# Layer 1: rescheduling of the next group's front units (turns, convolutions, backs) and of where the tensor engine waits for them inside a step

A Trainium2 kernel in raw Bass, reviewed for correctness before it was run.

## The reference

~~~python
import numpy as np
import jax
import jax.numpy as jnp
def _softmax(x, axis=-1):
    return jax.nn.softmax(x, axis=axis)
def _gelu(x):
    return jax.nn.gelu(x, approximate=True)
def _silu(x):
    return jax.nn.silu(x)
def _sigmoid(x):
    return jax.nn.sigmoid(x)
def _layernorm(x, axis=-1, eps=1e-5):
    m = jnp.mean(x, axis=axis, keepdims=True)
    v = jnp.var(x, axis=axis, keepdims=True)
    return (x - m) / jnp.sqrt(v + eps)
def _scatter_add(tgt, idx, src, axis=0):
    return tgt.at[idx].add(src)
def _segment_sum(src, seg, n):
    return jax.ops.segment_sum(src, seg, n)
kernel_name = 'mk_conv_seq_d2_conv_nchw96_679cf8'
def setup_inputs(seed: int = 0):
    np.random.seed(seed)
    _w = jnp.asarray
    def _rec_inputs():
        import jax
        import jax.numpy as jnp
        _gk = jax.random.key(seed)
        x = 7.572e-06 + 1 * jax.random.normal(jax.random.fold_in(_gk, 1), (32, 96, 56, 56), jnp.float32)
        return x
    x = _rec_inputs()
    def _L0_conv_setup():
        import jax, jax.numpy as jnp
        import numpy as np
        LN_EPS = 1e-05
        key = jax.random.key(seed)
        ks = jax.random.split(key, 8)
        dim, B, H, W = (96, 32, 56, 56)
        return {'x': jax.random.normal(ks[0], (B, dim, H, W), jnp.float32), 'conv_w': jax.random.normal(ks[1], (dim, 1, 7, 7), jnp.float32) * 0.05, 'conv_b': jax.random.normal(ks[2], (dim,), jnp.float32) * 0.05, 'ln_g': jnp.ones((dim,), jnp.float32), 'ln_b': jnp.zeros((dim,), jnp.float32), 'w1': jax.random.normal(ks[3], (dim, 4 * dim), jnp.float32) * 0.05, 'b1': jax.random.normal(ks[4], (4 * dim,), jnp.float32) * 0.05, 'w2': jax.random.normal(ks[5], (4 * dim, dim), jnp.float32) * 0.05, 'b2': jax.random.normal(ks[6], (dim,), jnp.float32) * 0.05, 'layer_scale': jnp.ones((dim, 1, 1), jnp.float32)}
    _L0_conv_all = _L0_conv_setup()
    _L0_conv_in = {k: v for k, v in _L0_conv_all.items() if k in ('conv_w', 'conv_b', 'ln_g', 'ln_b', 'w1', 'b1', 'w2', 'b2', 'layer_scale', )}
    del _L0_conv_all
    def _L1_conv_setup():
        import jax, jax.numpy as jnp
        import numpy as np
        B_SZ, D, H, W = (32, 96, 64, 64)
        N = 4
        R = 6
        K = 5
        EPS = 1e-09
        LOG_EPS = float(np.log(EPS))
        def _forward(x, conv_w, conv_b, x_proj_w, dt_w, dt_b, A_logs, Ds):
            B, C, h, w = x.shape
            L = h * w
            x = jax.lax.conv_general_dilated(x, conv_w, window_strides=(1, 1), padding=((K // 2, K // 2), (K // 2, K // 2)), dimension_numbers=('NCHW', 'OIHW', 'NCHW'), feature_group_count=C)
            x = x + conv_b[None, :, None, None]
            x = jax.nn.silu(x)
            xs = x.reshape(B, C, L)
            x_dbl = jnp.einsum('kd,bdl->bkl', x_proj_w, xs)
            dts, Bs, Cs = (x_dbl[:, :R], x_dbl[:, R:R + N], x_dbl[:, R + N:])
            delta = jax.nn.softplus(jnp.einsum('dr,brl->bdl', dt_w, dts) + dt_b[None, :, None])
            A = -jnp.exp(A_logs)
            log_dA = jnp.maximum(delta[:, :, None, :] * A[None, :, :, None], LOG_EPS)
            P = jnp.exp(jnp.cumsum(log_dA, axis=-1))
            dB_u = delta[:, :, None, :] * Bs[:, None, :, :] * xs[:, :, None, :]
            hs = P * jnp.cumsum(dB_u / jnp.maximum(P, EPS), axis=-1)
            y = jnp.einsum('bdnl,bnl->bdl', hs, Cs) + xs * Ds[None, :, None]
            return y.reshape(B, C, h, w)
        key = jax.random.key(seed)
        ks = jax.random.split(key, 8)
        x = jax.random.normal(ks[0], (B_SZ, D, H, W), dtype=jnp.float32)
        conv_w = jax.random.normal(ks[1], (D, 1, K, K), dtype=jnp.float32) * (1.0 / K)
        conv_b = jax.random.normal(ks[2], (D,), dtype=jnp.float32) * 0.02
        x_proj_w = jax.random.normal(ks[3], (R + 2 * N, D), dtype=jnp.float32) * D ** (-0.5)
        dt_w = jax.random.uniform(ks[4], (D, R), dtype=jnp.float32, minval=-R ** (-0.5), maxval=R ** (-0.5))
        dt = jnp.exp(jax.random.uniform(ks[5], (D,), dtype=jnp.float32) * (np.log(0.1) - np.log(0.001)) + np.log(0.001))
        dt = jnp.clip(dt, 0.0001, None)
        dt_b = dt + jnp.log(-jnp.expm1(-dt))
        A_logs = jnp.log(jnp.broadcast_to(jnp.arange(1, N + 1, dtype=jnp.float32), (D, N)))
        Ds = jnp.ones((D,), dtype=jnp.float32)
        return {'x': x, 'conv_w': conv_w, 'conv_b': conv_b, 'x_proj_w': x_proj_w, 'dt_w': dt_w, 'dt_b': dt_b, 'A_logs': A_logs, 'Ds': Ds}
    _L1_conv_all = _L1_conv_setup()
    _L1_conv_in = {k: v for k, v in _L1_conv_all.items() if k in ('conv_w', 'conv_b', 'x_proj_w', 'dt_w', 'dt_b', 'A_logs', 'Ds', )}
    del _L1_conv_all
    return {
        "x": x,
        "L0_conv_conv_w": _L0_conv_in["conv_w"],
        "L0_conv_conv_b": _L0_conv_in["conv_b"],
        "L0_conv_ln_g": _L0_conv_in["ln_g"],
        "L0_conv_ln_b": _L0_conv_in["ln_b"],
        "L0_conv_w1": _L0_conv_in["w1"],
        "L0_conv_b1": _L0_conv_in["b1"],
        "L0_conv_w2": _L0_conv_in["w2"],
        "L0_conv_b2": _L0_conv_in["b2"],
        "L0_conv_layer_scale": _L0_conv_in["layer_scale"],
        "L1_conv_conv_w": _L1_conv_in["conv_w"],
        "L1_conv_conv_b": _L1_conv_in["conv_b"],
        "L1_conv_x_proj_w": _L1_conv_in["x_proj_w"],
        "L1_conv_dt_w": _L1_conv_in["dt_w"],
        "L1_conv_dt_b": _L1_conv_in["dt_b"],
        "L1_conv_A_logs": _L1_conv_in["A_logs"],
        "L1_conv_Ds": _L1_conv_in["Ds"],
    }
def reference(x, L0_conv_conv_w, L0_conv_conv_b, L0_conv_ln_g, L0_conv_ln_b, L0_conv_w1, L0_conv_b1, L0_conv_w2, L0_conv_b2, L0_conv_layer_scale, L1_conv_conv_w, L1_conv_conv_b, L1_conv_x_proj_w, L1_conv_dt_w, L1_conv_dt_b, L1_conv_A_logs, L1_conv_Ds):
    import jax
    import jax.numpy as jnp
    def _L0_conv_ref(x, conv_w, conv_b, ln_g, ln_b, w1, b1, w2, b2, layer_scale):
        import jax, jax.numpy as jnp
        import numpy as np
        LN_EPS = 1e-05
        dim = x.shape[1]
        h = jax.lax.conv_general_dilated(x, conv_w, window_strides=(1, 1), padding=((3, 3), (3, 3)), dimension_numbers=('NCHW', 'OIHW', 'NCHW'), feature_group_count=dim)
        h = h + conv_b[None, :, None, None]
        h = jnp.transpose(h, (0, 2, 3, 1))
        mu = jnp.mean(h, axis=-1, keepdims=True)
        var = jnp.var(h, axis=-1, keepdims=True)
        h = (h - mu) * jax.lax.rsqrt(var + LN_EPS) * ln_g + ln_b
        h = jax.nn.gelu(jnp.einsum('bhwc,cf->bhwf', h, w1) + b1, approximate=False)
        h = jnp.einsum('bhwf,fc->bhwc', h, w2) + b2
        h = jnp.transpose(h, (0, 3, 1, 2)) * layer_scale[None]
        return h + x
    def _L1_conv_ref(x, conv_w, conv_b, x_proj_w, dt_w, dt_b, A_logs, Ds):
        import jax, jax.numpy as jnp
        import numpy as np
        B_SZ, D, H, W = (32, 96, 64, 64)
        N = 4
        R = 6
        K = 5
        EPS = 1e-09
        LOG_EPS = float(np.log(EPS))
        def _forward(x, conv_w, conv_b, x_proj_w, dt_w, dt_b, A_logs, Ds):
            B, C, h, w = x.shape
            L = h * w
            x = jax.lax.conv_general_dilated(x, conv_w, window_strides=(1, 1), padding=((K // 2, K // 2), (K // 2, K // 2)), dimension_numbers=('NCHW', 'OIHW', 'NCHW'), feature_group_count=C)
            x = x + conv_b[None, :, None, None]
            x = jax.nn.silu(x)
            xs = x.reshape(B, C, L)
            x_dbl = jnp.einsum('kd,bdl->bkl', x_proj_w, xs)
            dts, Bs, Cs = (x_dbl[:, :R], x_dbl[:, R:R + N], x_dbl[:, R + N:])
            delta = jax.nn.softplus(jnp.einsum('dr,brl->bdl', dt_w, dts) + dt_b[None, :, None])
            A = -jnp.exp(A_logs)
            log_dA = jnp.maximum(delta[:, :, None, :] * A[None, :, :, None], LOG_EPS)
            P = jnp.exp(jnp.cumsum(log_dA, axis=-1))
            dB_u = delta[:, :, None, :] * Bs[:, None, :, :] * xs[:, :, None, :]
            hs = P * jnp.cumsum(dB_u / jnp.maximum(P, EPS), axis=-1)
            y = jnp.einsum('bdnl,bnl->bdl', hs, Cs) + xs * Ds[None, :, None]
            return y.reshape(B, C, h, w)
        return _forward(x, conv_w, conv_b, x_proj_w, dt_w, dt_b, A_logs, Ds)
    def _gn(v, G=32, eps=1e-5):
        B_, C_, H_, W_ = v.shape
        g = v.reshape(B_, G, C_ // G, H_, W_)
        m = jnp.mean(g, axis=(2, 3, 4), keepdims=True)
        s = jnp.var(g, axis=(2, 3, 4), keepdims=True)
        return ((g - m) / jnp.sqrt(s + eps)).reshape(v.shape)
    def _ln_c(v, eps=1e-6):
        m = jnp.mean(v, axis=1, keepdims=True)
        s = jnp.var(v, axis=1, keepdims=True)
        return (v - m) / jnp.sqrt(s + eps)
    def _ln_t(v, eps=1e-5):
        m = jnp.mean(v, axis=-1, keepdims=True)
        s = jnp.var(v, axis=-1, keepdims=True)
        return (v - m) / jnp.sqrt(s + eps)
    def _to_tokens(v):
        B_, C_, H_, W_ = v.shape
        return v.reshape(B_, C_, H_ * W_).transpose(0, 2, 1)
    def _from_tokens(t, like):
        B_, C_, H_, W_ = like.shape
        return t.transpose(0, 2, 1).reshape(B_, C_, H_, W_)
    x = _L0_conv_ref(x, L0_conv_conv_w, L0_conv_conv_b, L0_conv_ln_g, L0_conv_ln_b, L0_conv_w1, L0_conv_b1, L0_conv_w2, L0_conv_b2, L0_conv_layer_scale)
    x = _L1_conv_ref(x, L1_conv_conv_w, L1_conv_conv_b, L1_conv_x_proj_w, L1_conv_dt_w, L1_conv_dt_b, L1_conv_A_logs, L1_conv_Ds)
    return x
_drawn_inputs = setup_inputs
def setup_inputs(seed=0):
    import zlib
    import numpy as np
    out = dict(_drawn_inputs(seed))
    spreads = {'L0_conv_ln_g': (1.0, 0.2),
     'L0_conv_ln_b': (0.0, 0.3),
     'L0_conv_layer_scale': (1.0, 0.2),
     'L1_conv_Ds': (1.0, 0.2)}
    factors = {'L1_conv_conv_b': 2.892, 'L1_conv_dt_w': 4.693}
    for name, (base, spread) in spreads.items():
        noise = np.random.default_rng([zlib.crc32(name.encode()), seed]).standard_normal(out[name].shape)
        drawn = base * np.exp(spread * noise) if base else spread * noise
        out[name] = jnp.asarray(drawn.astype(out[name].dtype))
    for name, factor in factors.items():
        out[name] = (out[name] * factor).astype(out[name].dtype)
    return out
~~~

## The kernel before

This version passed the check below.

Parts that the change does not touch are left out, as marked.

~~~python
from contextlib import ExitStack
import numpy as np
import concourse.bass as bass
from concourse import mybir
F32 = mybir.dt.float32
F32R = mybir.dt.float32r
ALU = mybir.AluOpType
ACT = mybir.ActivationFunctionType
AX_X = mybir.AxisListType.X
ds = bass.ds
IMAGES, C, H, W = 32, 96, 56, 56
L = H * W
GI = 4
GROUPS = IMAGES // GI
ROWS = 2
TOK = ROWS * W
IMG_BLK = H // ROWS
BLOCKS = GI * IMG_BLK
BLKS = 4
BT = BLKS * TOK
BANDS = L // BT
UNITS = GI * BANDS
BANK = 512
CQ = 4
QUNITS = C // CQ
TW = 4
# ... lines 27 to 33 left out
FF = 4 * C
FT = FF // 128
FS = 2
LN_EPS = 1e-5
CHUNK = 7
CHUNKS = BLOCKS // CHUNK
HELD = 2
# ... lines 41 to 45 left out
CB = 32
CBS = C // CB
# ... lines 48 to 50 left out
HALVES = 2
SLABS = 3
AHEAD = 5
ZSTEPS = 3
U_SLOTS = 3
U_AHEAD = U_SLOTS
H_SLOTS = 6
Y_LAG = 2
Z_SLOTS = 2
DA_SLOTS = 6
N, R = 4, 6
EPS = 1e-9
LOG_EPS = float(np.log(np.float32(EPS)))
TILES = GI * C // 128
STEPS = TILES * N
XB = 32
DT0 = 4 * GI
ONE = DT0 + 2 * R
XD = N * XB
# ... lines 70 to 76 left out
def layer0(nc, groups, x, t1, consts, x1):
    xrow = x.rearrange("b c h w -> (b c) (h w)")
    ximg = x.rearrange("b c h w -> (b c) h w")
    with ExitStack() as ctx:
        def sb(name, shape, dt=F32):
            return ctx.enter_context(nc.sbuf_tensor(name, shape, dt))
        def pb(name):
            return ctx.enter_context(nc.psum_tensor(name, [128, BANK], F32))
        def sem(name):
            return ctx.enter_context(nc.semaphore(name))
# ... lines 87 to 100 left out
        taps = [sb(f"taps1_{i}", [128, CQ, KT1, TOK]) for i in range(SLOTS1)]
        conv = sb("conv1", [TOK, BLOCKS, C])
        sq = [sb(f"sq{i}", [TOK, CHUNK, C]) for i in range(2)]
        ln_part = sb("ln_part", [TOK, BLOCKS, QUNITS // 2])
# ... lines 105 to 120 left out
        ps_down = pb("ps_down")
        ident_in = sem("ident_in")
        staged_in = sem("staged_in")
        consts_in = sem("consts_in")
# ... lines 125 to 166 left out
        def staged(k):
            return conv[0:C, :, :].rearrange("p b c -> p (b c)")[:, (k - 1) * L:k * L]
        BORDERS = 4
        TURNS = GI * TURNS1
        TURN = {BANDS * (i - 1) + 3 + k: i * TURNS1 + 2 * k for i in range(1, GI) for k in range(TURNS1 // 2)}
        PREPARED = 5
        last = groups - 1
        HELD_UNITS = range(UNITS - HELD, UNITS)
        @block.sync
        def _(sp):
# ... lines 177 to 192 left out
            def load_xres(f, u):
                sp.dma_start(xres[u % 2][:, :],
                             xrow[ds((f * GI + u // BANDS) * C, C), (u % BANDS) * BT:(u % BANDS + 1) * BT]
                             ).then_inc(xres_ready[u % 2], 16)
            sp.dma_start(*loads[0]).then_inc(ident_in, 16)
            sp.wait_ge(xpad_zero, BORDERS)
            load_image(0, 0)
# ... lines 200 to 211 left out
            def conv_taps(g, more):
                for q in range(QUNITS):
                    if more or q + SLOTS1 < QUNITS:
                        sp.wait_ge(conv_done, g * QUNITS + q + 1)
                        load_taps((q + SLOTS1) % QUNITS)
            def unit(g, u, more):
                if more and (u == 0 or u % BANDS == BANDS - 1) and (u + 1) // BANDS + 1 < GI:
                    i = (u + 1) // BANDS + 1
                    sp.wait_ge(win_turned, (g + 1) * TURNS + TURNS1 * i)
# ... lines 221 to 278 left out
        def _(dve):
# ... lines 280 to 303 left out
            def channel_sums(g, k):
                dve.wait_ge(conv_kept, g * QUNITS + 2 * k + 2)
                nc.vector.tensor_reduce(ln_part[:, :, k], conv[:, :, 2 * k * CQ:(2 * k + 2) * CQ], AX_X,
                                        ALU.add).then_inc(ln_part_ready, 1)
            def ln(g, c, step):
                n = g * CHUNKS + c + 1
                blocks = conv[:, c * CHUNK:(c + 1) * CHUNK, :]
                wide = [TOK, CHUNK, C]
                k = c % 2
# ... lines 313 to 326 left out
                elif step == 4:
                    dve.wait_ge(ln_ss_ready, n)
                    nc.vector.tensor_scalar(ln_var[k][:, :], ln_ss[k][:, :], 1.0 / C, LN_EPS, ALU.mult,
                                            ALU.add).then_inc(ln_var_ready, 1)
                else:
                    dve.wait_ge(rstd_ready, n)
                    nc.vector.tensor_tensor(blocks, blocks, ln_rstd[k][:, :].unsqueeze(2).broadcast_to(wide),
# ... lines 334 to 348 left out
            def keep_conv(g):
                for q in range(QUNITS):
                    dve.wait_ge(conv_done, g * QUNITS + q + 1)
                    nc.vector.tensor_tensor(
                        conv[:, :, q * CQ:(q + 1) * CQ].rearrange("p b c -> p c b"),
                        ps_stage[q % 2][0:TOK, 0:CQ * BLOCKS].rearrange("p (c b) -> p c b", c=CQ),
                        bias_row[:, q * CQ:(q + 1) * CQ].unsqueeze(2).broadcast_to([TOK, CQ, BLOCKS]),
# ... lines 356 to 417 left out
        def _(act):
# ... lines 419 to 421 left out
            def square(g, c):
                act.wait_ge(ln_centred, g * CHUNKS + c + 1)
                nc.scalar.activation(sq[c % 2][:, :, :], conv[:, c * CHUNK:(c + 1) * CHUNK, :],
                                     ACT.Square).then_inc(sq_ready, 1)
            def hn_high_part(g, u):
# ... lines 427 to 439 left out
            def begin(g, more, held):
                if held:
# ... lines 442 to 452 left out
                    if more:
                        keep_windows(g + 1, 3)
                else:
                    if more:
                        keep_windows(g + 1, 1)
# ... lines 458 to 493 left out
        def _(pe):
            def turn_windows(f, first, n):
# ... lines 496 to 498 left out
                if n >= 2:
                    pe.wait_ge((win_kept_dve, win_kept_act)[n % 2], f * (TURNS // 2) + n // 2)
                elif not first:
                    pe.wait_ge(conv_kept, f * QUNITS)
                pixels = xpad[:, :, :].rearrange("p r w -> p (r w)")
# ... lines 504 to 507 left out
            def convolve(g):
                pe.wait_ge(win_kept_dve, (g + 1) * (TURNS // 2))
                pe.wait_ge(win_kept_act, (g + 1) * (TURNS // 2))
                for q in range(QUNITS):
# ... lines 512 to 521 left out
                    mm.then_inc(conv_done, 1)
            def back(g, u):
                pe.wait_ge(ln_scaled, g * CHUNKS + (u * BLKS + BLKS - 1) // CHUNK + 1)
                if u >= 2:
                    pe.wait_ge(hn_ready, g * UNITS + u - 1)
                for j in range(BLKS):
                    mm = nc.tensor.transpose(ps_back[u % 2][0:C, j * TOK:(j + 1) * TOK],
                                             conv[:, u * BLKS + j, :], ident[0:TOK, 0:TOK])
                mm.then_inc(back_done, 1)
            def up(g, u):
# ... lines 532 to 557 left out
            def begin(g, more, held):
# ... lines 559 to 570 left out
                if held:
                    down(g - 1, b)
                back(g, 0)
                if more:
                    for n in (4, 5):
                        turn_windows(g + 1, False, n)
            def unit(g, u, more):
# ... lines 578 to 581 left out
                if u + 1 < UNITS:
                    back(g, u + 1)
                if more and u in TURN:
                    turn_windows(g + 1, False, TURN[u])
# ... lines 586 to 588 left out
            def group(g, after):
                for u in range(UNITS - HELD):
                    unit(g, u, True)
                back(g, UNITS - 1)
                down(g, UNITS - HELD - 1)
                convolve(g + 1)
                begin(g + 1, after, True)
            pe.wait_ge(ident_in, 16)
            for n in range(TURNS):
                turn_windows(0, True, n)
# ... lines 599 to 612 left out
def layer1(nc, groups, x1, t2, consts, out):
    x1img = x1.rearrange("r (h w) -> r h w", h=H)
    with ExitStack() as ctx:
        def sb(name, shape, dt=F32):
            return ctx.enter_context(nc.sbuf_tensor(name, shape, dt))
        def pb(name):
            return ctx.enter_context(nc.psum_tensor(name, [128, BANK], F32))
        def sem(name):
            return ctx.enter_context(nc.semaphore(name))
# ... lines 622 to 635 left out
        taps = [sb(f"taps2_{i}", [128, CQ, KT2, TOK]) for i in range(SLOTS2)]
        conv = sb("conv2", [TOK, IMG_BLK, GI * C])
        xs = sb("xs", [128, TILES, L])
        xd = sb("xd", [XD, BT])
# ... lines 640 to 669 left out
        a_ready = sem("a_ready")
        ident_in = sem("ident2_in")
        xpad_zero = sem("x1pad_zero")
        z_step = sem("z_step")
        delta_ready = sem("delta_ready")
        dxs_ready = sem("dxs_ready")
        d_a_ready = sem("d_a_ready")
        b_ready = sem("b_ready")
        c_ready = sem("c_ready")
        clipped = sem("clipped")
        q_done = sem("q_done")
        u_done = sem("u_done")
        gated = sem("gated")
        b_kept = sem("b_kept")
        c_kept = sem("c_kept")
        h_done = sem("h_done")
        hc_done = sem("hc_done")
        q_kept = sem("q_kept")
        h_kept = sem("h_kept")
        y_added = sem("y_added")
        y_kept = sem("y_kept")
        y_stored = sem("y_stored")
        block = ctx.enter_context(nc.Block())
        last = groups - 1
        CONSTS = 16 * 7
        BORDERS = 4
        PREPARED = 4 + TILES + 3
        S = BANDS * STEPS
        RUNS = BANDS * TILES
        B_UNITS = BANDS * N
        KEPT = (BANDS - 1) * STEPS
        CONVS = CB // CQ
        turns = [[("turn", cb, i, p) for i in range(GI) for p in range(TURNS2)] for cb in range(CBS)]
        assert len(turns[0]) == CONVS
        units, schedule, backs = [], [[] for _ in range(S)], [[] for _ in range(S)]
        def place(step, unit, at_once=False):
            i, count = len(units), HALVES if unit[0] == "conv" else 1
            units.append(unit)
            for piece in range(count):
                schedule[step].append((i, piece))
                if piece + 1 == count or not at_once:
                    step += 1
            return step
        def place_backs(step, runs):
            for t, b in runs:
                backs[step].append(len(units))
                units.append(("back", t, b, 0))
        for k in range(CONVS):
            place(k, turns[0][k])
        step = CONVS
        for cb in range(CBS):
            for k in range(CONVS):
                if cb + 1 == CBS and k == CONVS // 2:
                    place_backs(step, [(0, 3), (0, 4)] + [(1, b) for b in range(5)])
                last_cb = cb + 1 == CBS
                step = place(step, ("conv", cb, k, 0), last_cb and k in (1, 5))
                if cb == 1 and k == 2:
                    place_backs(step, [(0, b) for b in range(3)])
                if not last_cb:
                    step = place(step, turns[cb + 1][k])
        assert step < 6 * STEPS
        place_backs(step, [(2, b) for b in range(5)])
        EARLY = len(units)
        place_backs(0, [(t, b) for b in (BANDS - 2, BANDS - 1) for t in range(TILES)])
        FRONT = len(units)
        assert FRONT == CBS * (GI * TURNS2 + CONVS) + RUNS
        bank = [ps_front[(i + (i >= EARLY)) % 2] for i in range(FRONT)]
        unit_step = [None] * FRONT
        for step in range(S):
            for i, piece in schedule[step]:
                if piece == 0:
                    unit_step[i] = step
        kept_at = [[] for _ in range(S)]
        for step in range(S):
            for i, piece in schedule[step]:
                if units[i][0] == "turn" or piece == HALVES - 1:
                    kept_at[step + 1].append(i)
        turn_unit = [units.index(("turn", k // GI, k % GI, TURNS2 - 1)) for k in range(CBS * GI)]
        conv_unit = [units.index(("conv", k // CONVS, k % CONVS, 0)) for k in range(QUNITS)]
        back_unit = {(t, b): units.index(("back", t, b, 0)) for t in range(TILES) for b in range(BANDS)}
        PROJECT_AT = (0, 0, 1)
        XD_AT = 2
        SPLIT_AT = 3
        DELTA_AT = (4, 5, 8)
        Z_AT = (5, 6, 9)
        SUM_AT, LAST_SUM_AT = (8, 9), 0
        DXS_AT, LAST_DXS_AT = (9, 11), 1
        SPREAD_B_AT, KEEP_B_AT = (6, 7, 8, 9), (7, 8, 9, 10)
        SPREAD_C_AT, KEEP_C_AT = (10, 11), (11,)
        SPREAD_C_NOW, KEEP_C_NOW = {0: 2, 1: 3}, {0: 1, 1: 2, 2: 3}
        def z_bank(t):
            return ps_prep[(1 + t) % 2]
        def next_band(g, b):
            return (g, b + 1) if b + 1 < BANDS else (g + 1, 0)
        @block.sync
        def _(sp):
            sp.dma_start(ident[:, :], consts["ident"]).then_inc(ident_in, 16)
            small = [(xproj[:, :, :], consts["xproj"]),
                     (xs[:, 0, 0:2 * 128], consts["sel"]),
                     (xs[:, 1, 0:TILES * 128], consts["dtw"]),
                     (ds_col[:, :], consts["ds"]),
                     (conv_bias[:, :], consts["cb2"]), (low_rows[:, :], consts["low_rows"]),
                     (a_neg[:, :, :], consts["a_logs"])]
            def load_slab(f, first, k):
                if k >= SLABS:
                    sp.wait_ge(front_done, f * FRONT + turn_unit[k - SLABS] + 1)
                elif not first:
                    sp.wait_ge(front_done, (f - 1) * FRONT + turn_unit[k - SLABS] + 1)
                rows = slice(CB * (k % SLABS), CB * (k % SLABS) + CB)
# ... lines 779 to 781 left out
            def load_taps(f, first, k):
                if k >= SLOTS2:
                    sp.wait_ge(front_done, f * FRONT + conv_unit[k - SLOTS2] + 1)
                elif not first:
                    sp.wait_ge(front_done, (f - 1) * FRONT + conv_unit[k - SLOTS2] + 1)
                sp.dma_start(taps[k % SLOTS2][:, :, :, :], t2[k]).then_inc(taps_ready[k % SLOTS2], 16)
# ... lines 788 to 805 left out
            def group(g, ahead):
                todo = loads[SLABS:] if ahead else []
                for s in range(S):
                    if ahead == 2 and s == S - 2 * STEPS:
# ... lines 810 to 826 left out
        def _(pool):
# ... lines 828 to 837 left out
            def split(f, b, first=False):
                pool.wait_ge(xd_ready, (f * BANDS + b + 1) * 2)
                if not first:
                    pool.wait_ge(c_ready, (f * BANDS + b) * N)
                nc.gpsimd.tensor_tensor(parts[:, :], xd[:, :], high[:, :],
                                        ALU.subtract).then_inc(parts_ready, 1)
            def times_x(f, b, t, first=False):
                pool.wait_ge(delta_ready, f * RUNS + b * TILES + t + 1)
                if t + 1 == TILES:
                    pool.wait_ge(u_done, (f * BANDS + b) * STEPS + 1)
                elif not first:
                    pool.wait_ge(u_done, (f * BANDS + b - 1) * STEPS + (t + 1) * N)
                nc.gpsimd.tensor_tensor(dxs[:, t, :], delta[:, t, :], xs[:, t, b * BT:(b + 1) * BT],
                                        ALU.mult).then_inc(dxs_ready, 1)
            def times_b(g, s, first=False):
# ... lines 853 to 855 left out
                if n == 0:
                    pool.wait_ge(dxs_ready, g * RUNS + s // N + 1)
                if not first:
                    pool.wait_ge(gated, g * S + s - U_SLOTS + 2)
                nc.gpsimd.tensor_tensor(u[s % U_SLOTS][:, :], dxs[:, t, :], b_rows[n][:, :],
# ... lines 861 to 870 left out
            def group(g, more):
                for s in range(S):
                    b, j = s // STEPS, s % STEPS
                    f, fb = next_band(g, b)
                    prepare = more or b + 1 < BANDS
                    if s > 0:
                        times_c(g, s - 1)
# ... lines 878 to 898 left out
        def _(dve):
# ... lines 900 to 915 left out
            def sum_delta(f, b, t, first=False):
                n = f * RUNS + b * TILES + t + 1
                dve.wait_ge(z_step, n * ZSTEPS)
                if t + 1 == TILES:
                    dve.wait_ge(d_a_ready, (f * BANDS + b) * STEPS + 1)
                elif not first:
                    dve.wait_ge(d_a_ready, (f * BANDS + b - 1) * STEPS + (t + 1) * N)
                    dve.wait_ge(dxs_ready, n - TILES)
                nc.vector.scalar_tensor_tensor(delta[:, t, :], z_bank(t)[:, 0:BT], 0.0, z_log[t % Z_SLOTS][:, :],
                                               ALU.max, ALU.add).then_inc(delta_ready, 1)
            def scan_q(g, s):
# ... lines 927 to 929 left out
                if s > 1:
                    dve.wait_ge(q_kept, g * KEPT + min(s - 1, KEPT))
                first = q_first[:, 0:1] if b == 0 else q_last[:, j:j + 1]
                nc.vector.tensor_tensor_scan(ps_q[s % 2][:, 0:BT], d_a[s % DA_SLOTS][:, :],
                                             no_q.broadcast_to([128, BT]), first,
# ... lines 935 to 963 left out
            def group(g, more):
                scan_q(g, 0)
                for s in range(S):
# ... lines 967 to 972 left out
                    if j == LAST_SUM_AT:
                        sum_delta(g, b, TILES - 1)
                    if (more or b + 1 < BANDS) and j in SUM_AT:
                        sum_delta(f, fb, SUM_AT.index(j))
                    if s + 1 < S:
# ... lines 978 to 986 left out
        def _(act):
            def keep_front(f, i):
                kind, cb, k, p = units[i]
                act.wait_ge(front_done, f * FRONT + i + 1)
                if kind == "turn":
                    src = bank[i][0:WIN2, 0:TW2 * CB].rearrange("p (w c) -> p w c", c=CB)
                    dst = win[cb % 2][:, :, k, p * TW2:(p + 1) * TW2].rearrange("p c w -> p w c")
                else:
                    src = bank[i][0:TOK, 0:CQ * BLOCKS].rearrange("p (c i b) -> p c i b", c=CQ, i=GI)
                    dst = conv[:, :, cb * 128:(cb + 1) * 128].rearrange("p b (i c) -> p c i b",
                                                                        i=GI)[:, k * CQ:(k + 1) * CQ, :, :]
                nc.scalar.activation(dst, src, ACT.Copy).then_inc(front_kept, 1)
            def silus(f, burst):
                act.preload_act_table_set("silu_and_others")
                for i in burst:
                    _, t, b, _ = units[i]
                    act.wait_ge(front_done, f * FRONT + i + 1)
# ... lines 1004 to 1006 left out
            def keep_xd(f, b, first=False):
                act.wait_ge(xd_done, f * BANDS + b + 1)
                if not first:
                    act.wait_ge(parts_ready, f * BANDS + b)
                nc.scalar.activation(xd[:, :], ps_prep[0][:, 0:BT], ACT.Identity,
# ... lines 1012 to 1014 left out
            def softplus(f, b, t, late, first=False):
# ... lines 1016 to 1019 left out
                    nc.scalar.activation(z, z, ACT.Ln, bias=1.0).then_inc(z_step, 1)
                    return
                act.wait_ge(z_done, f * RUNS + b * TILES + t + 1)
                if t >= Z_SLOTS:
                    act.wait_ge(delta_ready, f * RUNS + b * TILES + t - Z_SLOTS + 1)
                elif not first:
                    act.wait_ge(delta_ready, f * RUNS + b * TILES)
                nc.scalar.activation(z, z_bank(t)[:, 0:BT], ACT.Abs).then_inc(z_step, 1)
                act.wait_ge(z_step, n + 1)
                nc.scalar.activation(z, z, ACT.Exp, scale=-1.0).then_inc(z_step, 1)
            def clip_a(g, s, first=False):
                b, t, n = s % S // STEPS, s % STEPS // N, s % N
                if n == 0:
                    act.wait_ge(delta_ready, g * RUNS + s // N + 1)
                if not first:
                    act.wait_ge(h_done, g * S + s - DA_SLOTS + 2)
                nc.scalar.activation(d_a[s % DA_SLOTS][:, :], delta[:, t, :], ACT.Relu, bias=log_eps[:, 0:1],
                                     scale=a_neg[:, t, n:n + 1]).then_inc(clipped, 1)
            def exp_a(g, s):
                act.wait_ge(clipped, g * S + s + 1)
                nc.scalar.activation(d_a[s % DA_SLOTS][:, :], d_a[s % DA_SLOTS][:, :], ACT.Exp,
                                     bias=LOG_EPS).then_inc(d_a_ready, 1)
            def keep_b(f, b, n, first=False):
                act.wait_ge(b_ready, f * B_UNITS + b * N + n + 1)
                if not first:
                    act.wait_ge(u_done, f * S + b * STEPS - N + n + 1)
                nc.scalar.activation(b_rows[n][:, :], ps_bc[:, 0:BT], ACT.Copy).then_inc(b_kept, 1)
            def keep_c(f, b, n, first=False):
                act.wait_ge(c_ready, f * B_UNITS + b * N + n + 1)
                if not first:
                    act.wait_ge(hc_done, f * S + b * STEPS + n + 1)
                nc.scalar.activation(c_rows[n][:, :], ps_bc[:, 0:BT], ACT.Copy).then_inc(c_kept, 1)
            def keep_y(g, r):
                act.wait_ge(y_added, g * S + (r + 1) * N + H_SLOTS)
                act.wait_ge(y_stored, (g * RUNS + r + 1) * 16)
                nc.scalar.activation(y[:, :], ps_y[:, 0:BT], ACT.Copy).then_inc(y_kept, 1)
            def group(g, more):
                for s in range(S):
                    b, j = s // STEPS, s % STEPS
                    f, fb = next_band(g, b)
                    ahead = s + DA_SLOTS - 1
                    prepare = more or b + 1 < BANDS
                    if more or ahead < S:
                        clip_a(g, ahead)
                    if s > N and (s - N - 1) % N == 0:
                        keep_y(g, (s - N - 1) // N)
                    if prepare and j == XD_AT:
                        keep_xd(f, fb)
                    if more and s <= CONVS:
                        for i in kept_at[s]:
                            keep_front(g + 1, i)
                    if prepare and j - 1 in Z_AT:
                        softplus(f, fb, Z_AT.index(j - 1), True)
                    if prepare and j in KEEP_B_AT:
                        keep_b(f, fb, KEEP_B_AT.index(j))
                    if prepare and j in KEEP_C_AT:
                        keep_c(f, fb, KEEP_C_AT.index(j))
                    if j in KEEP_C_NOW:
                        keep_c(g, b, KEEP_C_NOW[j])
                    if more or ahead < S:
                        exp_a(g, ahead)
                    if prepare and j in Z_AT:
                        softplus(f, fb, Z_AT.index(j), False)
                    if more and s > CONVS:
                        for i in kept_at[s]:
                            keep_front(g + 1, i)
                    if s == 0:
                        silus(g, backs[0])
                    elif more and backs[s]:
                        silus(g + 1, backs[s])
                keep_y(g, RUNS - 1)
            act.preload_act_table_set("natural_log_exp_and_others")
            act.wait_ge(consts_in, CONSTS)
            nc.scalar.activation(a_neg[:, :, :], a_neg[:, :, :], ACT.Exp).then_inc(a_ready, 1)
            act.wait_ge(prepared, PREPARED)
            for i in range(EARLY):
                if units[i][0] != "back":
                    keep_front(0, i)
                elif units[i - 1][0] != "back":
                    silus(0, next(burst for burst in backs if i in burst))
            keep_xd(0, 0, True)
            for t in range(TILES):
                softplus(0, 0, t, False, True)
                softplus(0, 0, t, True, True)
            for s in range(DA_SLOTS - 1):
                clip_a(0, s, True)
            for s in range(DA_SLOTS - 1):
                exp_a(0, s)
            for n in range(N):
                keep_b(0, 0, n, True)
            keep_c(0, 0, 0, True)
            if last:
                with act.Fori(0, last) as g:
                    group(g, True)
            group(last, False)
        @block.tensor
        def _(pe):
            def front_waits(f, i, first=False):
                kind, cb, k, p = units[i]
                need = i if i == EARLY else i - 1
                if kind == "turn":
                    slab = cb * GI + k
                    pe.wait_ge(slab_ready[slab % SLABS], (f * (CBS * GI // SLABS) + slab // SLABS + 1) * 16)
                elif kind == "conv":
                    n = cb * CONVS + k
                    pe.wait_ge(taps_ready[n % SLOTS2], (f * (QUNITS // SLOTS2) + n // SLOTS2 + 1) * 16)
                    need = max(need, units.index(("turn", cb, GI - 1, TURNS2 - 1)) + 1)
                else:
                    need = max(need, units.index(("conv", cb, CONVS - 1, 0)) + 1)
                if need > 0 or not first:
                    pe.wait_ge(front_kept, f * FRONT + need)
                if kind == "turn":
                    pe.wait_ge(ident_in, 16)
            def front(i, piece):
                kind, cb, k, p = units[i]
                if kind == "turn":
                    slab = cb * GI + k
                    rows = slice(CB * (slab % SLABS), CB * (slab % SLABS) + CB)
                    pixels = xpad[rows, :, :].rearrange("p r w -> p (r w)")
                    for w in range(TW2):
                        mm = nc.tensor.transpose(bank[i][0:WIN2, w * CB:(w + 1) * CB],
                                                 pixels[:, (p * TW2 + w) * WIN2:(p * TW2 + w + 1) * WIN2],
                                                 ident[rows, rows])
                else:
                    n = cb * (CB // CQ) + k
                    for c in range(piece * CQ // HALVES, (piece + 1) * CQ // HALVES):
                        for w in range(KT2):
                            mm = nc.tensor.matmul(
                                bank[i][0:TOK, c * BLOCKS:(c + 1) * BLOCKS],
                                taps[n % SLOTS2][0:WIN2, c, w, :],
                                win[cb % 2][:, k * CQ + c, :, w:w + IMG_BLK],
                                start=(w == 0), stop=(w == KT2 - 1))
                if kind == "turn" or piece == HALVES - 1:
                    mm.then_inc(front_done, 1)
            def back(f, i):
                _, t, b, _ = units[i]
                front_waits(f, i)
                for j in range(BLKS):
                    mm = nc.tensor.transpose(bank[i][:, j * TOK:(j + 1) * TOK],
                                             conv[:, b * BLKS + j, t * 128:(t + 1) * 128], ident[0:TOK, 0:TOK])
                mm.then_inc(front_done, 1)
            def project(f, b, t, first=False):
                pe.wait_ge(front_kept, f * FRONT + back_unit[t, b] + 1)
                if t == 0 and not first:
                    pe.wait_ge(delta_ready, f * RUNS + (b - 1) * TILES + 2)
                mm = nc.tensor.matmul(ps_prep[0][:, 0:BT], xproj[:, t, :], xs[:, t, b * BT:(b + 1) * BT],
                                      start=(t == 0), stop=(t == TILES - 1))
                if t == TILES - 1:
                    mm.then_inc(xd_done, 1)
            def delta_rows(f, b, t, first=False):
                if t == 0:
                    pe.wait_ge(parts_ready, f * BANDS + b + 1)
                    if not first:
                        pe.wait_ge(delta_ready, f * RUNS + b * TILES)
                if t == 2:
                    pe.wait_ge(delta_ready, f * RUNS + b * TILES + 1)
                z = z_bank(t)
                for part in range(2):
                    mm = nc.tensor.matmul(z[:, 0:BT], dtw[part][:, t, :], parts[:, :],
                                          start=(part == 0), stop=(part == 1))
                mm.then_inc(z_done, 1)
            def spread(which, b, n):
                rows = slice(n * XB, (n + 1) * XB)
                return nc.tensor.matmul(ps_bc[:, 0:BT], sel[rows, which, :], parts[rows, :],
                                        start=True, stop=True)
            def spread_b(f, b, n, first=False):
                if n == 0:
                    pe.wait_ge(parts_ready, f * BANDS + b + 1)
                    if not first:
                        pe.wait_ge(c_kept, (f * BANDS + b) * N)
                else:
                    pe.wait_ge(b_kept, f * B_UNITS + b * N + n)
                spread(0, b, n).then_inc(b_ready, 1)
            def spread_c(f, b, n):
                if n == 0:
                    pe.wait_ge(b_kept, f * B_UNITS + (b + 1) * N)
                else:
                    pe.wait_ge(c_kept, f * B_UNITS + b * N + n)
                spread(1, b, n).then_inc(c_ready, 1)
            def add_y(g, s):
                b, t, n = s // STEPS, s % STEPS // N, s % N
                r = b * TILES + t
                if n == 0:
                    pe.wait_ge(y_kept, g * RUNS + r + 1)
                    nc.tensor.matmul(ps_y[:, 0:BT], skip[:, t, :], xs[:, t, b * BT:(b + 1) * BT],
                                     start=True, stop=False)
                pe.wait_ge(hc_done, g * S + s + 1 + N)
                nc.tensor.matmul(ps_y[:, 0:BT], ident[:, :], h[s % H_SLOTS][:, :],
                                 start=False, stop=(n == N - 1)).then_inc(y_added, 1)
            def group(g, more):
                for s in range(S):
                    b, j = s // STEPS, s % STEPS
                    f, fb = next_band(g, b)
                    prepare = more or b + 1 < BANDS
                    if s >= Y_LAG:
                        add_y(g, s - Y_LAG)
                    if j in SPREAD_C_NOW:
                        spread_c(g, b, SPREAD_C_NOW[j])
                    for t in range(TILES):
                        if prepare and j == PROJECT_AT[t]:
                            project(f, fb, t)
                    if prepare and j in DELTA_AT:
                        delta_rows(f, fb, DELTA_AT.index(j))
                    if prepare and j in SPREAD_B_AT:
                        spread_b(f, fb, SPREAD_B_AT.index(j))
                    if prepare and j in SPREAD_C_AT:
                        spread_c(f, fb, SPREAD_C_AT.index(j))
                    for i in backs[s] if more or s == 0 else ():
                        back(g if s == 0 else g + 1, i)
                    if more:
                        for i, piece in schedule[s]:
                            if piece == 0:
                                front_waits(g + 1, i)
                            front(i, piece)
                for s in range(S - Y_LAG, S):
                    add_y(g, s)
            pe.wait_ge(ident_in, 16)
            for i in range(EARLY):
                if units[i][0] == "back":
                    back(0, i)
                else:
                    front_waits(0, i, True)
                    for piece in range(HALVES if units[i][0] == "conv" else 1):
                        front(i, piece)
            pe.wait_ge(prepared, PREPARED)
            for t in range(TILES):
                project(0, 0, t, True)
            for t in range(TILES):
                delta_rows(0, 0, t, True)
            for n in range(N):
                spread_b(0, 0, n, True)
            for n in range(2):
                spread_c(0, 0, n)
            if last:
                with pe.Fori(0, last) as g:
                    group(g, True)
            group(last, False)
def banded(w, k):
    cols = W + k - 1
    kt = (ROWS + k - 1) // ROWS
    t = np.zeros((C, kt * ROWS, cols, ROWS, W), np.float32)
    for o in range(ROWS):
        for j in range(W):
            t[:, o:o + k, j:j + k, o, j] = w
    t = t.reshape(QUNITS, CQ, kt, ROWS * cols, TOK).transpose(0, 3, 1, 2, 4)
    return np.pad(t, ((0, 0), (0, 128 - ROWS * cols), (0, 0), (0, 0), (0, 0)))
def lay_out(i):
    image, channel = np.divmod(np.arange(128), CB)
    def rows(a):
        a = a.reshape((TILES, CB) + a.shape[1:]).swapaxes(0, 1)
        return np.ascontiguousarray(np.tile(a, (GI,) + (1,) * (a.ndim - 1)))
    xproj = np.zeros((128, TILES, XD), np.float32)
    dtw = np.zeros((XD, TILES, 128), np.float32)
    sel = np.zeros((XD, 2, 128), np.float32)
    low_rows = np.zeros((XD, 2), np.float32)
    low_rows[ONE, 1] = 1
    weights = i["L1_conv_x_proj_w"]
    for part in range(2):
        for t in range(TILES):
            for p in range(128):
                m, c = image[p], t * CB + channel[p]
# ... lines 1281 to 1301 left out
def program(nc, groups, a, out):
    x1 = nc.dram_tensor("x1_dram", (IMAGES * C, L), F32, kind="Internal").ap()
    layer0(nc, groups, a["x"], a["t1"], a, x1)
    layer1(nc, groups, x1, a["t2"], a, out)
def kernel(**inputs):
# ... lines 1307 to 1310 left out
    a = {name: nc.dram_tensor(f"in_{name}_dram", v.shape, mybir.dt.from_np(v.dtype), kind="ExternalInput").ap()
         for name, v in arrays.items()}
    out = nc.dram_tensor("out_dram", (IMAGES * C, L), F32, kind="ExternalOutput").ap()
# ... lines 1314 to 1317 left out
~~~

## The change

The change moves the tensor engine's waits for the next group's front units to the head of each step, so that the matmuls of a step can issue back to back instead of stalling just before the front unit. The first turns start one step later, so they no longer share step 0 with the burst of backs left from the current group. A third convolution of the last channel block is issued in one step to recover the lost step, and the scalar engine's early evacuation window is widened by one step to match. The repeated wait for the identity matrix is dropped, because the engine already waits for it once at the start.

~~~diff
--- before.py
+++ after.py
@@ -714,16 +714,16 @@
             for t, b in runs:
                 backs[step].append(len(units))
                 units.append(("back", t, b, 0))
         for k in range(CONVS):
-            place(k, turns[0][k])
-        step = CONVS
+            place(1 + k, turns[0][k])
+        step = CONVS + 1
         for cb in range(CBS):
             for k in range(CONVS):
                 if cb + 1 == CBS and k == CONVS // 2:
                     place_backs(step, [(0, 3), (0, 4)] + [(1, b) for b in range(5)])
                 last_cb = cb + 1 == CBS
-                step = place(step, ("conv", cb, k, 0), last_cb and k in (1, 5))
+                step = place(step, ("conv", cb, k, 0), last_cb and k in (1, 3, 5))
                 if cb == 1 and k == 2:
                     place_backs(step, [(0, b) for b in range(3)])
                 if not last_cb:
                     step = place(step, turns[cb + 1][k])
@@ -1064,9 +1064,9 @@
                     if s > N and (s - N - 1) % N == 0:
                         keep_y(g, (s - N - 1) // N)
                     if prepare and j == XD_AT:
                         keep_xd(f, fb)
-                    if more and s <= CONVS:
+                    if more and s <= CONVS + 1:
                         for i in kept_at[s]:
                             keep_front(g + 1, i)
                     if prepare and j - 1 in Z_AT:
                         softplus(f, fb, Z_AT.index(j - 1), True)
@@ -1079,9 +1079,9 @@
                     if more or ahead < S:
                         exp_a(g, ahead)
                     if prepare and j in Z_AT:
                         softplus(f, fb, Z_AT.index(j), False)
-                    if more and s > CONVS:
+                    if more and s > CONVS + 1:
                         for i in kept_at[s]:
                             keep_front(g + 1, i)
                     if s == 0:
                         silus(g, backs[0])
@@ -1127,10 +1127,8 @@
                 else:
                     need = max(need, units.index(("conv", cb, CONVS - 1, 0)) + 1)
                 if need > 0 or not first:
                     pe.wait_ge(front_kept, f * FRONT + need)
-                if kind == "turn":
-                    pe.wait_ge(ident_in, 16)
             def front(i, piece):
                 kind, cb, k, p = units[i]
                 if kind == "turn":
                     slab = cb * GI + k
@@ -1210,10 +1208,20 @@
                 for s in range(S):
                     b, j = s // STEPS, s % STEPS
                     f, fb = next_band(g, b)
                     prepare = more or b + 1 < BANDS
+                    burst = backs[s] if more or s == 0 else ()
+                    starts = [i for i, piece in schedule[s] if piece == 0] if more else ()
+                    if not burst:
+                        for i in starts:
+                            front_waits(g + 1, i)
                     if s >= Y_LAG:
                         add_y(g, s - Y_LAG)
+                    if burst and starts:
+                        for i in burst:
+                            back(g + 1, i)
+                        for i in starts:
+                            front_waits(g + 1, i)
                     if j in SPREAD_C_NOW:
                         spread_c(g, b, SPREAD_C_NOW[j])
                     for t in range(TILES):
                         if prepare and j == PROJECT_AT[t]:
@@ -1223,14 +1231,13 @@
                     if prepare and j in SPREAD_B_AT:
                         spread_b(f, fb, SPREAD_B_AT.index(j))
                     if prepare and j in SPREAD_C_AT:
                         spread_c(f, fb, SPREAD_C_AT.index(j))
-                    for i in backs[s] if more or s == 0 else ():
-                        back(g if s == 0 else g + 1, i)
+                    if burst and not starts:
+                        for i in burst:
+                            back(g if s == 0 else g + 1, i)
                     if more:
                         for i, piece in schedule[s]:
-                            if piece == 0:
-                                front_waits(g + 1, i)
                             front(i, piece)
                 for s in range(S - Y_LAG, S):
                     add_y(g, s)
             pe.wait_ge(ident_in, 16)
~~~

## The check

The check is the build for the chip, then a run in the instruction-level simulator with its race detector on. The run must end, and the outputs must be finite and agree with the reference within bounds. The ways it can end:

A. it passes
B. a data race: two accesses to the same memory (SBUF, PSUM or DRAM) that nothing orders, a PSUM bank conflict among them
C. a semaphore race: a wait that different increments can meet, or an increment or clear that is not ordered with a wait and can change what the wait sees
D. deadlock or hang: instructions wait on each other for ever, whether the build finds the cycle, the simulator stops, or the run times out
E. NaN or inf turns up in an output or on the way
F. wrong values: finite, but they differ from the reference by more than the check allows
G. a read of memory that was never written or still holds another tile's data, or an access out of bounds
H. the build refuses the kernel: no space, an operand or instruction that the hardware rules do not allow, or a check of the builder such as low-precision accumulation
I. the chip stops the program with an error

## The review, before the run

**New schedule.** `S` = 84, `CONVS` = 8, `TURNS2` = 2, `EARLY` = 63, `FRONT` = 69.
- Turns of block 0 (units 0–7) are now at steps 1–8.
- Block 0 runs over steps 9–32, block 1 over 33–56, block 2 over 57–69.
- The final `step` is 70, so `assert step < 6 * STEPS` holds. Bursts fall at steps 0, 41, 63 and 70.
- Unit order is unchanged, so `bank`, `turn_unit`, `conv_unit` and the front counts are unchanged.

**Closed points.**
- Identity: `pe.wait_ge(ident_in, 16)` still precedes the prologue in the PE program, so dropping the per-turn wait loses no ordering.
- Front banks: unit i still waits for unit i-2, and `need = i if i == EARLY` is kept. Unit 0 of the next group waits for 68 of the 69 kept units, which frees bank 0.
- Step 0: `starts` is empty, so the burst runs in the last branch with `g`. Step 70 uses `g + 1` there. Steps 41 and 63 run backs after `add_y`, then wait for the starts. Their silus end the same ACT step and need nothing later from PE.
- The last group has `starts = ()` and a burst only at step 0.
- `win` and `conv` reuse still follows PE order through `front_done`.
- Operands, shapes and numerics are untouched.

**Doubtful place: `front_waits` ahead of `add_y`.** PE now blocks on `front_kept` before it issues `add_y(g, s - Y_LAG)`. This is safe only if ACT can perform the required keep without that same `add_y`. Unit i starting at step s usually needs unit i-2, which ACT kept at step s-1 or earlier. The first convolution of a block is tighter, through `need = max(need, units.index(("turn", cb, GI - 1, TURNS2 - 1)) + 1)`.

Take unit 8, the first convolution of block 0, at PE step 9.
- It needs `front_kept >= (g+1)*69 + 8`, so unit 7 must be kept.
- Unit 7 is issued at step 8, so it is in `kept_at[9]` and ACT keeps it in its own step 9.
- In ACT step 9, `keep_front` comes after `if s > N and (s - N - 1) % N == 0: keep_y(...)`. For s = 9 the remainder is 0, so `keep_y(g, 1)` runs first. Widening the test to `s <= CONVS + 1` does not move the keep ahead of it.
- `keep_y(g, 1)` waits for `y_added >= g*84 + 8 + 6`. The 6 must be exactly the starting credit. With less, the final `keep_y` could never finish; with more, ACT would read `ps_y` before its last matmul. So eight adds of this group are required, the last being `add_y(g, 7)`.
- `add_y(g, 7)` belongs to PE step 9 and now sits behind `front_waits`. `backs[9]` is empty, so the `if not burst` branch takes the waits first.

In group 0, `y_added` stops at 13 of 14 and `front_kept` at 76 of 77. ACT waits for PE's add, and PE waits for ACT's keep. No other engine increments either semaphore at that point.

Before the change this convolution was at step 8, where no `keep_y` runs, and `add_y` came before the wait. The same alignment recurs at steps 33 and 57, both 1 modulo 4 and both needing a turn issued one step earlier. The one-step shift and the hoisted wait are each harmless alone but close a cycle together.

Earlier steps do not block. Turn k at step k+1 needs unit k-2, kept at ACT step k. Steps 1 and 2 need only the silus of ACT step 0. Layer 0 is unchanged, so the first failure is in layer 1, group 0, step 9.

**Least trust:** the hoisted `front_waits(g + 1, i)` at step 9 against `keep_y` in ACT step 9.

A 3%, B 1%, C 1%, D 93%, E 0%, F 1%, G 0%, H 1%, I 0%

Forecast: D

## The result

The version deadlocked.

~~~text
DeadlockException: Deadlock detected!
simulate(): machine quiescent with 5 timeline(s) still parked — deadlock:
  core 0 I-10323: parked on SemWait { wait: SyncWait { sync_type: semaphore, id: 173, ant_name: Some("b_kept"), wait_mode: sem_ge_reg, wait_value: None, wait_reg: Some("Pool_tmp_10319") }, receive_overhead_ns: 8 }
  core 0 I-18653: parked on SemWait { wait: SyncWait { sync_type: semaphore, id: 154, ant_name: Some("front_kept"), wait_mode: sem_ge_reg, wait_value: None, wait_reg: Some("PE_tmp_18649") }, receive_overhead_ns: 12 }
  core 0 I-20787: parked on SemWait { wait: SyncWait { sync_type: semaphore, id: 180, ant_name: Some("y_kept"), wait_mode: sem_ge_reg, wait_value: None, wait_reg: Some("SP_tmp_9609") }, receive_overhead_ns: 0 }
  core 0 I-20847: parked on SemWait { wait: SyncWait { sync_type: semaphore, id: 163, ant_name: Some("z_step"), wait_mode: sem_ge_reg, wait_value: None, wait_reg: Some("DVE_tmp_12130") }, receive_overhead_ns: 11 }
  core 0 I-20880: parked on SemWait { wait: SyncWait { sync_type: semaphore, id: 179, ant_name: Some("y_added"), wait_mode: sem_ge_reg, wait_value: None, wait_reg: Some("Activation_tmp_15419") }, receive_overhead_ns: 4 }
  Core 0: ACT waits for PE, PE waits for ACT.
  The program has branches, so an instruction said to be still to come may never run.
  Core 0: ACT is stuck at I-20880 (FusedRegOps, just before kernel.py:1055): y_added (Sem179) is 13 and must be >= 14. PE I-18450 (Matmult, kernel.py:1205) adds 1 on each pass of its loop, and PE is stuck in that loop at I-18653; 167 more instructions would add to it.
  Core 0: PE is stuck at I-18653 (RegisterAlu, just before kernel.py:1205): front_kept (Sem154) is 76 and must be >= 77. ACT I-15242 (Activation, kernel.py:1004) adds 1 on each pass of its loop, and ACT is stuck in that loop at I-20880; 74 more instructions would add to it.
  Core 0: SP is stuck at I-20787 (FusedRegOps, just before kernel.py:800): y_kept (Sem180) is 2 and must be >= 3. ACT I-15343 (Activation, kernel.py:1055) adds 1 on each pass of its loop, and ACT is stuck in that loop at I-20880; 41 more instructions would add to it.
  Core 0: DVE is stuck at I-20847 (FusedRegOps, just before kernel.py:924): z_step (Sem163) is 15 and must be >= 18. ACT I-15356 (Activation, kernel.py:1027) adds 1 on each pass of its loop, and ACT is stuck in that loop at I-20880; 116 more instructions would add to it.
[cut]
~~~

## The repair

A later version passed the same check. Against the failing version:

~~~diff
--- before.py
+++ after.py
@@ -1205,27 +1205,28 @@
                 nc.tensor.matmul(ps_y[:, 0:BT], ident[:, :], h[s % H_SLOTS][:, :],
                                  start=False, stop=(n == N - 1)).then_inc(y_added, 1)
             def group(g, more):
                 for s in range(S):
                     b, j = s // STEPS, s % STEPS
                     f, fb = next_band(g, b)
                     prepare = more or b + 1 < BANDS
                     burst = backs[s] if more or s == 0 else ()
                     starts = [i for i, piece in schedule[s] if piece == 0] if more else ()
-                    if not burst:
-                        for i in starts:
-                            front_waits(g + 1, i)
+                    early = [i for i in starts if units[i][0] == "turn"] if not burst else ()
+                    for i in early:
+                        front_waits(g + 1, i)
                     if s >= Y_LAG:
                         add_y(g, s - Y_LAG)
                     if burst and starts:
                         for i in burst:
                             back(g + 1, i)
-                        for i in starts:
+                    for i in starts:
+                        if i not in early:
                             front_waits(g + 1, i)
                     if j in SPREAD_C_NOW:
                         spread_c(g, b, SPREAD_C_NOW[j])
                     for t in range(TILES):
                         if prepare and j == PROJECT_AT[t]:
                             project(f, fb, t)
                     if prepare and j in DELTA_AT:
                         delta_rows(f, fb, DELTA_AT.index(j))
                     if prepare and j in SPREAD_B_AT:
~~~

## Which parts matter

Each of these was run through the same check:

- only the part of the repair at lines 1214 to 1216 (from `if not burst:`) of the failing version: failed with a data race ("RaceCondition: Single-core race (core 0) / READ(taps2_0) without proper synchronization with prior op WRITE(taps2_0) that updates taps2_ready0 to 144, but this READ only waited on taps2_ready0 >= 128. The prior op is SDMA packets on HWDGE queue of SP (qSPDynamicHW) engines 0,1,2,3,4,5,6,7,8,9,10,11,12,13,14,15 (#730 on engine 0). / Prior Instruction I-9576 :  SP DMACopy wait:S[front_done]>=R[SP_tmp_9573] out=[dt.float32@taps2_0_set:[[1344, 128], [1, 1344]]] in=[dt.float32@in_t2_dram_set:[[1344, 128], [1, 1344]]] queue=qSPDynamicHW mode=Copy oob_is_err=Tr")

## Why

**The fault.** On the tensor engine the failing version puts a wait in front of `add_y`, and on the scalar engine the answer to that wait stands behind another wait that only this `add_y` meets. The failing lines are in the tensor engine's `group`:

`if not burst:` / `for i in starts:` / `front_waits(g + 1, i)`

**Code order.** In each step from step 2 on that has no burst of backs, the tensor engine runs these waits, then `add_y(g, s - Y_LAG)`, then the matmuls of `front`. In the early steps (`s <= CONVS + 1`) the scalar engine runs `clip_a`, then `keep_y` where one falls in the step, then `keep_front`.

**The arithmetic.** `FRONT` is 69, `S` is 84, `N` is 4 and `H_SLOTS` is 6.
- The eight turns of block 0 are units 0 to 7, now at steps 1 to 8. The first convolution, unit 8, starts at step 9.
- Its wait uses `units.index(("turn", cb, GI - 1, TURNS2 - 1)) + 1`, which is 8. For f = 1 the wait is `front_kept >= 69 + 8 = 77`. The tool shows 76 against 77, so unit 7 is not kept.
- Unit 7 is issued at step 8, so it is in `kept_at[9]`.
- In scalar-engine step 9, (9 - 5) % 4 = 0, so `keep_y(0, 1)` comes first. It waits for `y_added >= 8 + 6 = 14`. The tool shows 13.
- Taking 6 as the starting credit, 13 means adds 0 to 6 are done. Add 7 is `add_y(g, s - Y_LAG)` at tensor-engine step 9, behind the wait.

The scalar engine waits for add 7 from the tensor engine, and the tensor engine waits for unit 7 to be kept by the scalar engine. The tool places the parked wait "just before kernel.py:1205". Line 1205 is also where it names the matmul that raises `y_added`, so the wait does stand in front of `add_y`.

The other parked engines follow. The Vector engine wants `z_step >= 18` and has 15: the prologue gives 9 and two tiles of band 1 give 6. The third tile's `softplus` begins in scalar-engine step 9, behind `keep_y`, and ends in step 10. SP wants the third `y_kept`, which that same `keep_y` raises. The Pool engine waits for `b_kept`, which the scalar engine also raises.

By the same count, the first convolutions of blocks 1 and 2 (steps 33 and 57) meet a `keep_y` in the same way. The run stopped before them.

**The repair.** It has two parts.
- `early = [i for i in starts if units[i][0] == "turn"] if not burst else ()` keeps only the turns in front of `add_y`. Turn i needs units up to i - 2, which the scalar engine keeps in an earlier step, so no cycle forms.
- `for i in starts:` / `if i not in early:` gives every other unit its `front_waits` after `add_y`. Add 7 is then issued, `keep_y` can end, and unit 7 is kept.

This cures the fault: the needed order between the engines is restored and no wait is lost.

The first part alone ended in a race on `taps2_0`: a read had waited only for 128 where the load raises `taps2_ready0` to 144. With that part alone, convolutions in steps without a burst call `front_waits` nowhere, so they lose their tap, bank and window waits. The second part is therefore needed too. It uses `early`, so it cannot stand alone.

**Left in place.** The repair leaves the dropped `ident_in` wait, the third same-step convolution, the widened `CONVS + 1` window and the one-step shift in place, and that version passed. The shift does move the first convolution onto a step with a `keep_y`, but undoing it is not required.

**Not settled.** Whether the hoisted waits at the old steps would also hang is not run. The lines that give the starting credit of `y_added` are left out.

## On a chip

It would hang on a chip too: each of the two engines waits in its own instruction stream for a semaphore that only a later instruction of the other raises. This rests on the code and on the Trainium skill's "Debugging Trainium Hangs", which gives an unsatisfiable set of semaphore waits as a cause of kernel hangs.

## The review in hindsight

The review named the letter, the place and the numbers. The deciding step was to look at both engines inside one step: "so `keep_y(g, 1)` runs first. Widening the test to `s <= CONVS + 1` does not move the keep ahead of it." Together with unit 7 being in `kept_at[9]`, this closes the cycle. Its forecast of `y_added` at 13 of 14 and `front_kept` at 76 of 77 is what the tool printed. It derived the starting credit of 6 from what `keep_y` must wait for, although the lines that give it are left out.

One sentence goes beyond what was worked out: "The one-step shift and the hoisted wait are each harmless alone". For the shift, the repaired version bears it out, since it keeps the shift and passed. For the hoisted wait at the old steps, the review checked only that no `keep_y` falls on step 8. It did not go through the other waits in that scalar-engine step, and no run shows it.

The recurrence at steps 33 and 57 is right by the same count but was not reached.

## What to carry to other kernels

When a wait is moved earlier in an engine's program, list the increments it now stands in front of. For each, check whether the engine that must meet the wait needs one of them, directly or through another engine, before its own increment that meets the wait. When a schedule shifts by a step, redo this for the units with the tightest need, here the first convolution of a block, which needs the unit just before it. When such a wait is taken out of the early place, put it back after the blocked increment and before the instructions it guards: here, removing it without replacing it turned the deadlock into a data race.
